# A change to a kernel

A Trainium2 kernel in raw Bass. Each change is traced through the code before it is run; then its result is given, and at the end why.

## The inputs

From the reference program:

~~~python
kernel_name = 'mk_adj_resnorm_d4_adj_256_d163e9'
~~~

The reference program's inputs, by name, type and shape:

~~~text
x: float32 [128, 64, 256]
adj: float32 [64, 64]
L0_gnn_W1: float32 [256, 128]
L0_gnn_b1: float32 [128]
L0_gnn_W2: float32 [128, 256]
L0_gnn_b2: float32 [256]
L1_gnn_Wg0: float32 [256, 256]
L1_gnn_bg0: float32 [256]
L1_gnn_Wg1: float32 [256, 256]
L1_gnn_bg1: float32 [256]
L1_gnn_Wih: float32 [4, 1024, 256]
L1_gnn_Whh: float32 [4, 1024, 256]
L1_gnn_bih: float32 [4, 1024]
L1_gnn_bhh: float32 [4, 1024]
L2_gnn_W1: float32 [512, 256]
L2_gnn_b1: float32 [512]
L2_gnn_g1: float32 [512]
L2_gnn_be1: float32 [512]
L2_gnn_W2: float32 [256, 512]
L2_gnn_b2: float32 [256]
L2_gnn_g2: float32 [256]
L2_gnn_be2: float32 [256]
L3_gnn_Wq: float32 [256, 128]
L3_gnn_bq: float32 [128]
L3_gnn_Wk: float32 [256, 128]
L3_gnn_bk: float32 [128]
L3_gnn_Wv: float32 [256, 128]
L3_gnn_bv: float32 [128]
L3_gnn_Wo: float32 [128, 256]
L3_gnn_bo: float32 [256]
L3_gnn_alpha: float32 []
L3_gnn_gamma: float32 []
~~~

## The kernel

This version passes the check below. Parts that the changes do not touch are left out, as marked.

~~~python
from contextlib import ExitStack
import concourse.bass as bass
import numpy as np
from concourse import mybir
F32, F32R = mybir.dt.float32, mybir.dt.float32r
ALU = mybir.AluOpType
ACT = mybir.ActivationFunctionType
AX_X = mybir.AxisListType.X
NODES = 64
LEAF = 16
LEAVES = NODES // LEAF
FIRST_SWEEPS = 24
# ... lines 13 to 17 left out
BATCH, WIDTH = 128, 256
TOKENS = BATCH * NODES
TILE = 128
TILES = 4
GROUP = TILE * TILES
GROUPS = TOKENS // GROUP
KD = WIDTH // 128
HID0 = 128
HID2 = 512
# ... lines 27 to 31 left out
def tables():
# ... lines 33 to 43 left out
        "step": np.tile(np.arange(128) > 63, (128, 1)),
# ... lines 45 to 57 left out
    at, parts, where = 0, [], {}
# ... lines 59 to 65 left out
class Stage(ExitStack):
# ... lines 67 to 69 left out
    def semaphore(self, name):
        self.semaphores.append(self.enter_context(self.nc.semaphore(name)))
        return self.semaphores[-1]
# ... lines 73 to 88 left out
def tridiagonalise(nc, ctx, t, sym, q, ps, diag, sub, sup):
    def sb(name, shape):
        return ctx.enter_context(nc.sbuf_tensor("td_" + name, shape, F32))
    def sem(name):
        return ctx.semaphore("td_" + name)
# ... lines 94 to 96 left out
        sb(name, [N, N]) for name in ("u_right", "u_minus", "next_old", "next_row", "next_right"))
# ... lines 98 to 102 left out
    S = {name: col[:, i:i + 1] for i, name in enumerate(names)}
# ... lines 104 to 110 left out
    with nc.Block() as block:
        @block.vector
        def _(dve):
# ... lines 114 to 130 left out
            def reflect(i):
# ... lines 132 to 137 left out
                dve.reciprocal(S["inv"], S["norm"]).then_inc(chain, done.one())
                dve.wait_ge(chain, done.n)
                ts(S["norm_twice"], S["norm2"], S["inv"], S["norm"], ALU.mult, ALU.add).then_inc(chain, done.one())
# ... lines 141 to 205 left out
        def _(act):
            def root():
                act.wait_ge(norm2_ready, 1)
                act.sem_clear(norm2_ready)
                act.activation(S["norm"], S["norm2"], ACT.Sqrt).then_inc(norm_ready, 1)
# ... lines 211 to 229 left out
def split_leaves(nc, ctx, t, ps, diag, sub, sup, leaf):
    def sb(name, shape):
        return ctx.enter_context(nc.sbuf_tensor("lf_" + name, shape, F32))
    N = NODES
    chain, cols_ready, rows_ready = (ctx.semaphore("lf_" + s)
# ... lines 235 to 244 left out
    with nc.Block() as block:
        @block.vector
        def _(dve):
# ... lines 248 to 259 left out
            dve.tensor_copy(leaf["norm"], most).then_inc(chain, done.one())
# ... lines 261 to 265 left out
            dve.tensor_scalar(tmp, abssup, t["cut"][:, :], diag, ALU.mult, ALU.subtract).then_inc(chain, done.one())
# ... lines 267 to 287 left out
            dve.tensor_scalar(leaf["turn"], leaf["qr"], 2.0, -1.0, ALU.mult, ALU.add).then_inc(chain, done.one())
# ... lines 289 to 323 left out
def sweep_leaves(nc, ctx, t, ps, leaf):
    N, L, n1 = NODES, LEAF, LEAF - 1
    def sb(name, shape):
        return ctx.enter_context(nc.sbuf_tensor("sw_" + name, shape, F32))
# ... lines 328 to 344 left out
    S = {name: one[:, i:i + 1] for i, name in enumerate(names1)}
    chain, r2_ready, r_ready, y_ready, n_ready, active_ready, total_ready, flag_ready, flag_used = (
        ctx.semaphore("sw_" + s) for s in ("chain", "r2_ready", "r_ready", "y_ready", "n_ready", "active_ready",
# ... lines 348 to 351 left out
    with nc.Block() as block:
        @block.vector
        def _(dve):
# ... lines 355 to 364 left out
            def rotate(part):
# ... lines 366 to 375 left out
                elif part == 3:
                    tt(B["q"][:, 0:n1], B["q1"][:, 0:n1], B["q2"][:, 0:n1], ALU.subtract).then_inc(chain, done.one())
                else:
                    tt(z, B["q"], B["fac"], ALU.mult).then_inc(chain, done.one())
            def sweep():
# ... lines 381 to 411 left out
                tt(B["st"][:, 0:n1], act15, B["t"][:, 0:n1], ALU.subtract).then_inc(chain, done.one())
# ... lines 413 to 423 left out
                ts(S["h"], S["dk"], S["dl"], 0.5, ALU.subtract, ALU.mult).then_inc(chain, done.one())
# ... lines 425 to 429 left out
                tt(S["df"], S["h"], leaf["turn"], ALU.mult).then_inc(chain, done.one())
# ... lines 431 to 435 left out
                tt(S["A"], S["a1"], S["a2"], ALU.is_equal).then_inc(chain, done.one())
                dve.wait_ge(chain, done.n)
                ts(S["g1"], S["A"], leaf["qr"], -2.0, ALU.max, ALU.mult).then_inc(chain, done.one())
                ts(S["g2"], S["A"], leaf["ql"], -2.0, ALU.max, ALU.mult).then_inc(chain, done.one())
# ... lines 440 to 449 left out
                ts(S["nsig"], S["e2"], S["rd"], S["dl"], ALU.mult, ALU.subtract).then_inc(chain, done.one())
# ... lines 451 to 492 left out
                stt(B["u"][:, 0:n1], B["gam"][:, 1:L], S["nsig"], d[:, 1:L], ALU.subtract,
                    ALU.subtract).then_inc(chain, done.one())
                tt(B["nd"][:, 0:n1], B["gam"][:, 0:n1], d[:, 0:n1], ALU.subtract).then_inc(chain, done.one())
                tt(B["nd2"][:, 0:n1], d[:, 1:L], B["gam"][:, 1:L], ALU.subtract).then_inc(chain, done.one())
# ... lines 497 to 565 left out
def merge(nc, ctx, t, ps, leaf, lam, zbig, level):
    N = NODES
    def sb(name, shape):
        return ctx.enter_context(nc.sbuf_tensor(f"mg{level}_" + name, shape, F32))
    couple, zT, s_sb = sb("couple", [N, N]), sb("zT", [N, N]), sb("s", [N, N])
    z, zz, act, drow, ok, t1, t2, rel, vec, junk, junk2, junk3, part = (
# ... lines 572 to 576 left out
    S = {name: one[:, i:i + 1] for i, name in enumerate(names1)}
    chain, couple_ready, z_ready, n2_ready, n_ready, vec_ready, s_ready, s_moved, new_ready, moving_ready, total_ready = (
        ctx.semaphore(f"mg{level}_" + s) for s in (
# ... lines 580 to 587 left out
    with nc.Block() as block:
        @block.vector
        def _(dve):
# ... lines 591 to 623 left out
            ts(part[:, :], act[:, :], S["actc"], None, ALU.mult).then_inc(chain, done.one())
# ... lines 625 to 637 left out
            ts(S["gap"], S["next"], lam, None, ALU.subtract).then_inc(chain, done.one())
# ... lines 639 to 645 left out
            ts(rel[:, :], drow[:, :], lam, None, ALU.subtract).then_inc(chain, done.one())
            ts(junk3[:, :], part[:, :], -BIG, BIG, ALU.mult, ALU.add).then_inc(chain, done.one())
            dve.wait_ge(chain, done.n)
            tt(rel[:, :], rel[:, :], part[:, :], ALU.mult).then_inc(chain, done.one())
# ... lines 650 to 652 left out
            ts(t1[:, :], rel[:, :], S["hgap"], None, ALU.subtract).then_inc(chain, done.one())
# ... lines 654 to 667 left out
            ts(t1[:, :], drow[:, :], lam, S["x"], ALU.subtract, ALU.subtract).then_inc(chain, done.one())
            dve.wait_ge(chain, done.n)
            tt(rel[:, :], t1[:, :], part[:, :], ALU.mult).then_inc(chain, done.one())
# ... lines 671 to 676 left out
            def newton():
                dve.sem_clear(chain)
                done.n = 0
                ts(t1[:, :], rel[:, :], S["root"], None, ALU.subtract).then_inc(chain, done.one())
# ... lines 681 to 704 left out
            tt(S["dz"], S["root"], S["old"], ALU.subtract).then_inc(chain, done.one())
# ... lines 706 to 720 left out
            ts(t1[:, :], rel[:, :], S["root"], None, ALU.subtract).then_inc(chain, done.one())
# ... lines 722 to 771 left out
def eigenvectors(nc, ctx, t, ps, sym, u2):
    N = NODES
    def sb(name, shape):
        return ctx.enter_context(nc.sbuf_tensor("eg_" + name, shape, F32))
# ... lines 776 to 786 left out
    spread_chain = ctx.semaphore("eg_spread")
# ... lines 788 to 799 left out
    chain, q_turned, q_moved, u_ready = (ctx.semaphore("eg_" + s)
# ... lines 801 to 820 left out
def prepare(nc, ctx, t, ps, m, adj, adjT, bg0, alpha, gamma, sym):
    N = NODES
    def sb(name, shape):
        return ctx.enter_context(nc.sbuf_tensor("pr_" + name, shape, F32))
# ... lines 825 to 828 left out
    chain, deg_ready, dinv_ready, cols_ready, rows_ready, half_ready = (
        ctx.semaphore("pr_" + s) for s in (
# ... lines 831 to 833 left out
    with nc.Block() as block:
# ... lines 835 to 849 left out
        def _(dve):
# ... lines 851 to 859 left out
            ts(c["deg"], c["outdeg"], c["indeg"], c["own"], ALU.add, ALU.subtract).then_inc(chain, done.one())
# ... lines 861 to 872 left out
            stt(lap[:, :], ident2[:, :], c["deg"], adj[:, :], ALU.mult, ALU.subtract).then_inc(chain, done.one())
            stt(lapT[:, :], ident2[:, :], c["deg"], adjT[:, :], ALU.mult, ALU.subtract).then_inc(chain, done.one())
# ... lines 875 to 887 left out
            tt(work[:, :], adjT[:, :], ident2[:, :], ALU.subtract).then_inc(chain, done.one())
# ... lines 889 to 895 left out
            ts(m["keep"][:, :], adj[:, :], 0.0, None, ALU.not_equal).then_inc(chain, done.one())
            dve.wait_ge(chain, done.n)
            ts(m["masked"][:, :], m["keep"][:, :], -MASKED, MASKED, ALU.mult, ALU.add).then_inc(chain, done.one())
            dve.wait_ge(chain, done.n)
def spread_vectors(nc, ctx, t, ps, m, u2):
    chain, turned, ready = (ctx.semaphore("sv_" + s) for s in ("chain", "turned", "ready"))
# ... lines 902 to 915 left out
class LayerNorm:
    def __init__(self, nc, ctx, name):
        def sb(n, shape):
            return ctx.enter_context(nc.sbuf_tensor(name + n, shape, F32))
# ... lines 920 to 923 left out
        self.chain, self.var_ready, self.rstd_ready, self.half_ready, self.powered, self.r_free, self.written = (
            ctx.semaphore(name + s) for s in (
# ... lines 926 to 954 left out
    def normalise(self, eng, out, vector=False):
        eng.wait_ge(self.rstd_ready, 1)
        eng.sem_clear(self.rstd_ready)
        eng.sem_clear(self.written)
        for i in range(TILES):
            if vector:
                eng.tensor_scalar(out[:, i, :], self.r[:, i, :], self.rstd[:, i, :], self.shift[:, i, :], ALU.mult,
                                  ALU.add).then_inc(self.written, 1)
            else:
                eng.activation(out[:, i, :], self.r[:, i, :], ACT.Identity, bias=self.shift[:, i, :],
                               scale=self.rstd[:, i, :]).then_inc(self.written, 1)
        eng.wait_ge(self.written, TILES)
        eng.sem_inc(self.r_free, 1)
def group(big, g):
    return big[:, :, bass.ds(g * GROUP, GROUP)]
def tiles(x, g):
    return x[:, bass.ds(g * TILES, TILES), :]
def spectral_and_mixing(nc, ctx, t, ps, m, w, x, residual, big):
    def sb(name, shape):
        return ctx.enter_context(nc.sbuf_tensor("s_" + name, shape, F32))
# ... lines 975 to 977 left out
    ln = LayerNorm(nc, ctx, "s_ln")
    (xin_ready, a0_ready, a0_moved, hid_ready, hid_moved, y_ready, y_moved, z_ready, x1_ready, x1_tostore, x1_stored,
     a1_ready, a1_moved, g_ready, g_summed, h1_ready, b_ready, b_moved, c_ready, c_summed, c_free, chain, xin_free,
     c_used, x1_written, z_free) = (
        ctx.semaphore("s_" + s) for s in (
# ... lines 983 to 988 left out
    with nc.Block() as block:
        @block.tensor
        def _(pe):
            def aggregate(src, mix, out, ready):
                for k in range(KD):
                    for i in range(TILES):
                        mm = pe.matmul(out[:, k, i * TILE:(i + 1) * TILE], src[:, i, k * 128:(k + 1) * 128], mix[:, :],
                                       start=True, stop=True)
                mm.then_inc(ready, 1)
# ... lines 998 to 1047 left out
            def step(layer0, second, third, ahead):
                if layer0:
                    hidden()
                if second:
                    pe.wait_ge(z_free, 1)
                    pe.sem_clear(z_free)
                if third:
                    conv2()
                if second:
                    a1()
                if layer0:
                    out0()
                if second:
                    conv1()
                if layer0:
                    back0(pair_in_use=third)
                if ahead:
                    a0()
                if second:
                    a2()
# ... lines 1068 to 1081 left out
        def _(act):
            def move(src, dst, taken, given, func=ACT.Copy, **more):
                act.wait_ge(taken, 1)
                act.sem_clear(taken)
                act.activation(dst, src, func, **more).then_inc(given, 1)
# ... lines 1087 to 1096 left out
            def relu2(g):
                act.wait_ge(c_summed, 1)
                act.sem_clear(c_summed)
                act.activation(group(big, g), h2sum[:, :, :], ACT.Relu).then_inc(c_used, 1)
            def step(g, layer0, second_group, third_group, ahead):
                if layer0:
                    relu0()
                if third_group:
                    relu2(g - 2)
                if second_group:
                    second()
                    relu1()
                if ahead:
                    first()
                if second_group:
                    third()
# ... lines 1113 to 1115 left out
            with act.Fori(2, GROUPS - 1) as g:
                step(g, True, True, True, True)
            step(GROUPS - 1, True, True, True, False)
            step(GROUPS, False, True, True, False)
            step(GROUPS + 1, False, False, True, False)
        @block.vector
        def _(dve):
# ... lines 1123 to 1127 left out
            def norm0(g):
                dve.wait_ge(z_ready, 1)
                dve.sem_clear(z_ready)
                ln.add(dve, Z, tiles(x, g))
                dve.sem_inc(z_free, 1)
                ln.statistics(dve)
                dve.wait_ge(x1_stored, 1)
                dve.sem_clear(x1_stored)
                ln.normalise(dve, x1, vector=True)
# ... lines 1137 to 1143 left out
            def bias2():
# ... lines 1145 to 1148 left out
                reps = GROUP // NODES
# ... lines 1150 to 1158 left out
            def step(g, layer0, second, third):
                if third:
                    bias2()
                if layer0:
                    bias0()
                if second:
                    bias1()
                if layer0:
                    norm0(g)
            dve.sem_inc(ln.r_free, 1)
# ... lines 1169 to 1171 left out
            with dve.Fori(2, GROUPS) as g:
                step(g, True, True, True)
            step(GROUPS, False, True, True)
            step(GROUPS + 1, False, False, True)
        @block.gpsimd
        def _(pool):
            def stage(g):
                pool.tensor_copy(xin[:, :, :], tiles(x, g)).then_inc(xin_ready, 1)
            ln.begin(pool)
            stage(0)
            with pool.Fori(0, GROUPS - 1) as g:
# ... lines 1183 to 1185 left out
                ln.power(pool)
            ln.power(pool)
        @block.sync
        def _(sp):
            sp.sem_inc(x1_stored, 1)
            with sp.Fori(0, GROUPS) as g:
# ... lines 1192 to 1198 left out
class Windows:
    def __init__(self, big, p):
        self.big, self.p = big, p
# ... lines 1202 to 1206 left out
    def nodes(self, k, u, step):
        flat = self.big[:, k, bass.ds(u * (self.batches * NODES), self.batches * NODES)]
# ... lines 1209 to 1215 left out
def lstm(nc, ctx, ps, big, sources, biases):
    def sb(name, shape):
        return ctx.enter_context(nc.sbuf_tensor("l_" + name, shape, F32))
    PARTS = HIGH, LOW = range(2)
    I, FG, G, O = range(4)
    MATRIX = KD * 4 * WIDTH
# ... lines 1222 to 1225 left out
    first_landed, raw_landed, raw_ready, raw_used = (
        ctx.semaphore("l_" + s) for s in ("first_landed", "raw_landed", "raw_ready", "raw_used"))
    gates_ready, banks_free, h_ready, gates_moved, c_ready, t_ready, act_chain, gates_used = (
        [ctx.semaphore(f"l_{s}{j}") for j in range(KD)] for s in (
            "gates_ready", "banks_free", "h_ready", "gates_moved", "c_ready", "t_ready", "act_chain", "gates_used"))
    nodes_ready, nodes_used = ([ctx.semaphore(f"l_{s}{i}") for i in range(2)] for s in ("nodes_ready", "nodes_used"))
    dve_chain, pool_chain, weights_ready = (
        ctx.semaphore("l_" + s) for s in ("dve_chain", "pool_chain", "weights_ready"))
    def high_of(eng, p, at, src):
        return eng.tensor_copy(weights[p % 2][:, HIGH, bass.ds(at, src.shape[1])].bitcast(F32R), src)
    def low_of(eng, p, at, src):
        high, low = (weights[p % 2][:, part, bass.ds(at, src.shape[1])] for part in PARTS)
        return eng.tensor_tensor(low.bitcast(F32R), src, high, ALU.subtract)
# ... lines 1239 to 1250 left out
    def high_nodes(eng, cut, k, u, step, slot):
        return eng.tensor_copy(cut.windows(nodes_in[:, slot, HIGH, k, :]).bitcast(F32R), cut.nodes(k, u, step))
    def low_nodes(eng, cut, k, u, step, slot):
        return eng.tensor_tensor(cut.windows(nodes_in[:, slot, LOW, k, :]).bitcast(F32R), cut.nodes(k, u, step),
                                 cut.windows(nodes_in[:, slot, HIGH, k, :]), ALU.subtract)
    def gate_order(step):
        return (I, G, O) if step == 0 else (I, G, FG, O)
    cuts = {p: Windows(big, p) for p in range(1, SKIPS + 1)}
    with nc.Block() as block:
        @block.sync
        def _(sp):
            for cut in cuts.values():
                p, rounds = cut.p, cut.rounds
                chunk = 2 * MATRIX // rounds
                if p < SKIPS:
                    if p == 1:
                        sp.sem_inc(raw_used, 1)
                    with sp.Fori(0, rounds) as r:
# ... lines 1269 to 1276 left out
        def _(pe):
            for cut in cuts.values():
# ... lines 1279 to 1283 left out
                def products(j, step, matrix, src, start, stop):
                    for gate in gate_order(step):
                        for k in range(KD):
                            at = matrix * MATRIX + (k * 4 + gate) * WIDTH + j * 128
                            for w_part, part in ((HIGH, HIGH), (HIGH, LOW), (LOW, HIGH)):
                                mm = pe.matmul(ps[:, 4 * j + gate, 0:n], w[:, w_part, at:at + 128].bitcast(F32R),
                                               src[:, part, k, 0:n].bitcast(F32R),
                                               start=start and k == 0 and w_part == part,
                                               stop=stop and k == KD - 1 and w_part == LOW)
                    return mm
                with pe.Fori(0, rounds):
                    for i in range(span * p):
                        step, slot = i % p, i % 2
                        pe.wait_ge(nodes_ready[slot], 1)
                        pe.sem_clear(nodes_ready[slot])
                        for j in range(KD):
                            pe.wait_ge(banks_free[j], 1)
                            pe.sem_clear(banks_free[j])
                            mm = products(j, step, 0, nodes_in[:, slot], True, step == 0)
# ... lines 1303 to 1311 left out
        def _(act):
            for cut in cuts.values():
# ... lines 1314 to 1318 left out
                with act.Fori(0, rounds):
                    for i in range(span * p):
                        for j in range(KD):
# ... lines 1322 to 1339 left out
                            act.activation(gates[:, j, G, 0:n], cell[:, j, 0:n], ACT.Tanh).then_inc(t_ready[j], 1)
        @block.vector
        def _(dve):
            for cut in cuts.values():
# ... lines 1344 to 1357 left out
                def new_state(u, step, j):
                    go, gt = gates[:, j, O, :], gates[:, j, G, :]
                    dve.wait_ge(t_ready[j], 1)
                    dve.sem_clear(t_ready[j])
# ... lines 1362 to 1367 left out
                    else:
                        high, low = (state[:, step % 2, part, j, 0:n] for part in PARTS)
# ... lines 1370 to 1374 left out
                        dve.tensor_tensor(low.bitcast(F32R), h_full[:, j, 0:n], high,
                                          ALU.subtract).then_inc(dve_chain, done.one())
# ... lines 1377 to 1390 left out
                    dve.sem_inc(nodes_ready[0], 1)
                with dve.Fori(0, rounds) as r:
                    for i in range(span * p):
                        for j in range(KD):
                            update_cell(i % p, j)
                            new_state(r * span + i // p, i % p, j)
        @block.gpsimd
        def _(pool):
            def split_nodes(cut, u, step, slot):
                pool.wait_ge(nodes_used[slot], 1)
                pool.sem_clear(nodes_used[slot])
                pool.sem_clear(pool_chain)
                done = Count()
                for k in range(KD):
                    high_nodes(pool, cut, k, u, step, slot).then_inc(pool_chain, done.one())
                pool.wait_ge(pool_chain, done.n)
                for k in range(KD):
                    low_nodes(pool, cut, k, u, step, slot).then_inc(pool_chain, done.one())
                pool.wait_ge(pool_chain, done.n)
                pool.sem_inc(nodes_ready[slot], 1)
            def split_round(cut, r, last=False):
                steps = cut.span * cut.p
                for i in range(1, steps + (0 if last else 1)):
                    split_nodes(cut, r * cut.span + i // cut.p, i % cut.p, i % 2)
                if cut.p < SKIPS:
                    if last:
                        split_nodes(cuts[cut.p + 1], 0, 0, 0)
                    chunk = 2 * MATRIX // cut.rounds
                    pool.wait_ge(raw_ready, 1)
                    pool.sem_clear(raw_ready)
                    pool.sem_clear(pool_chain)
                    high_of(pool, cut.p + 1, r * chunk, raw[:, 0:chunk]).then_inc(pool_chain, 1)
                    pool.wait_ge(pool_chain, 1)
                    low_of(pool, cut.p + 1, r * chunk, raw[:, 0:chunk]).then_inc(pool_chain, 1)
                    pool.wait_ge(pool_chain, 2)
                    pool.sem_inc(raw_used, 1)
            pool.sem_inc(nodes_used[1], 1)
            for cut in cuts.values():
                with pool.Fori(0, cut.rounds - 1) as r:
                    split_round(cut, r)
                split_round(cut, cut.rounds - 1, last=True)
                if cut.p < SKIPS:
                    pool.sem_inc(weights_ready, 1)
# ... lines 1434 to 1446 stand in the diff
        @block.tensor
        def _(pe):
            def turn():
                pe.wait_ge(h_moved, 1)
                pe.sem_clear(h_moved)
                for k in range(KD):
                    for i in range(TILES):
                        mm = pe.transpose(T[:, i, k * 128:(k + 1) * 128], h[:, k, i * TILE:(i + 1) * TILE],
                                          t["ident"][:, :])
                mm.then_inc(t_ready, 1)
            def aggregate():
                pe.wait_ge(x2_ready, 1)
                pe.sem_clear(x2_ready)
                for k in range(KD):
                    for i in range(TILES):
# ... lines 1462 to 1499 stand in the diff
                dve.wait_ge(x_back, 1)
                dve.sem_clear(x_back)
                dve.sem_inc(x_wanted, 1)
                dve.wait_ge(t_ready, 1)
                dve.sem_clear(t_ready)
# ... lines 1505 to 1515 stand in the diff
                dve.sem_clear(chain)
                done = Count()
                for c in range(FC2):
                    dve.bn_stats(stats[:, c, bass.ds(g, 1), :].rearrange("p a b -> p (a b)"),
# ... lines 1520 to 1532 stand in the diff
                pool.wait_ge(x2_tostore, 1)
                pool.sem_clear(x2_tostore)
                pool.tensor_copy(tiles(x, g), x2[:, :, :]).then_inc(x2_stored, 1)
            ln.begin(pool)
            pool.sem_inc(x2_stored, 1)
            ln.power(pool)
            with pool.Fori(1, GROUPS) as g:
                store(g - 1)
                ln.power(pool)
            store(GROUPS - 1)
        @block.sync
        def _(sp):
            with sp.Fori(0, GROUPS) as g:
                sp.dma_start(tiles(x, g), residual[bass.ds(g, 1)].rearrange("o p t d -> (o p) t d")).then_inc(x_landed, 16)
                sp.wait_ge(x_landed, 16)
                sp.sem_clear(x_landed)
                sp.sem_inc(x_back, 1)
                sp.wait_ge(x_wanted, 1)
                sp.sem_clear(x_wanted)
def batch_norm(nc, ctx, name, stats, chunks, bias, gain, shift, scale, offset):
    with Stage(nc) as own:
        def sb(n, shape):
            return own.enter_context(nc.sbuf_tensor(name + n, shape, F32))
        mv, var, half, mean, diff = (sb("mv", [128, chunks, 2]), sb("var", [128, chunks, 1]),
                                     sb("half", [128, chunks, 1]), sb("mean", [128, chunks]), sb("diff", [128, chunks]))
        chain, var_ready, power_ready, half_ready = (own.semaphore(name + s) for s in (
            "chain", "var_ready", "power_ready", "half_ready"))
        with nc.Block() as block:
            @block.vector
            def _(dve):
                done = Count()
                for c in range(chunks):
                    dve.bn_aggr(mv[:, c, :],
                                stats[:, c, :, :].rearrange("p g s -> p (g s)")).then_inc(chain, done.one())
                dve.wait_ge(chain, done.n)
                dve.tensor_tensor(mean[:, :], mv[:, :, 0], bias, ALU.add).then_inc(chain, done.one())
                dve.tensor_scalar(var[:, :, :], mv[:, :, 1:2], NORM_EPS, None, ALU.add).then_inc(var_ready, 1)
                dve.wait_ge(chain, done.n)
                dve.tensor_tensor(diff[:, :], bias, mean[:, :], ALU.subtract).then_inc(chain, done.one())
                dve.wait_ge(power_ready, 1)
                dve.tensor_tensor(scale, var[:, :, 0], gain, ALU.mult).then_inc(chain, done.one())
                dve.wait_ge(chain, done.n)
                dve.tensor_tensor(diff[:, :], diff[:, :], scale, ALU.mult).then_inc(chain, done.one())
# ... lines 1576 to 1584 left out
def split_weights(nc, ctx, raw, parts):
    chain = ctx.semaphore("sp_chain")
    with nc.Block() as block:
        @block.vector
        def _(dve):
            done = Count()
            for src, dst in zip(raw, parts):
                dve.tensor_copy(dst[:, 0, :].bitcast(F32R), src).then_inc(chain, done.one())
                dve.wait_ge(chain, done.n)
                dve.tensor_tensor(dst[:, 1, :].bitcast(F32R), src, dst[:, 0, :], ALU.subtract).then_inc(chain, done.one())
            dve.wait_ge(chain, done.n)
def normalised_products(nc, ctx, ps, w, big, scale, offset, stats):
    def sb(name, shape):
        return ctx.enter_context(nc.sbuf_tensor("n_" + name, shape, F32))
    PARTS = HIGH, LOW = range(2)
    agg, h, h_full = sb("agg", [128, 2, 2, KD, GROUP]), sb("h", [128, 2, FC2, GROUP]), sb("h_full", [128, FC2, GROUP])
    f_ready, h_ready, full_ready = ([ctx.semaphore(f"n_{s}{c}") for c in range(FC2)] for s in (
        "f_ready", "h_ready", "full_ready"))
    agg_ready = [ctx.semaphore(f"n_agg_ready{i}") for i in range(2)]
    o_ready, o_moved, o_seen, o_tostats, chain, act_chain = (ctx.semaphore("n_" + s) for s in (
        "o_ready", "o_moved", "o_seen", "o_tostats", "chain", "act_chain"))
    W, O = ps[:, 0:4, :], ps[:, 4:6, :]
    PASSES = ((HIGH, HIGH), (HIGH, LOW), (LOW, HIGH))
    with nc.Block() as block:
        @block.tensor
        def _(pe):
            def widen(slot):
                pe.wait_ge(agg_ready[slot], 1)
                pe.sem_clear(agg_ready[slot])
                for c in range(FC2):
                    for k in range(KD):
                        at = k * HID2 + c * 128
                        for w_part, part in PASSES:
                            mm = pe.matmul(W[:, c, :], w["w1"][:, w_part, at:at + 128].bitcast(F32R),
                                           agg[:, slot, part, k, :].bitcast(F32R),
                                           start=k == 0 and w_part == part, stop=k == KD - 1 and w_part == LOW)
                    mm.then_inc(f_ready[c], 1)
            def narrow():
                pe.wait_ge(o_moved, 1)
                pe.sem_clear(o_moved)
                for c in range(FC2):
                    pe.wait_ge(h_ready[c], 1)
                    pe.sem_clear(h_ready[c])
                    for j in range(KD):
                        at = c * WIDTH + j * 128
                        for w_part, part in PASSES:
                            mm = pe.matmul(O[:, j, :], w["w2"][:, w_part, at:at + 128].bitcast(F32R),
                                           h[:, part, c, :].bitcast(F32R),
                                           start=c == 0 and w_part == part, stop=c == FC2 - 1 and w_part == LOW)
                mm.then_inc(o_ready, 1)
            with pe.Fori(0, GROUPS // 2):
                for slot in range(2):
                    widen(slot)
                    narrow()
        @block.scalar
        def _(act):
            act.sem_inc(o_moved, 1)
            with act.Fori(0, GROUPS) as g:
                for c in range(FC2):
                    act.wait_ge(f_ready[c], 1)
                    act.sem_clear(f_ready[c])
                    act.activation(h[:, HIGH, c, :].bitcast(F32R), W[:, c, :], ACT.Relu, bias=offset[:, c:c + 1],
                                   scale=scale[:, c:c + 1])
                    act.activation(h_full[:, c, :], W[:, c, :], ACT.Relu, bias=offset[:, c:c + 1],
# ... lines 1649 to 1651 left out
                act.activation(group(big, g), O, ACT.Copy).then_inc(act_chain, 1)
# ... lines 1653 to 1659 left out
        def _(dve):
            def split(g, slot):
                dve.sem_clear(chain)
                dve.tensor_copy(agg[:, slot, HIGH].bitcast(F32R), group(big, g)).then_inc(chain, 1)
                dve.wait_ge(chain, 1)
                dve.tensor_tensor(agg[:, slot, LOW].bitcast(F32R), group(big, g), agg[:, slot, HIGH],
                                  ALU.subtract).then_inc(agg_ready[slot], 1)
            def step(g, slot, more=True):
                for c in range(FC2):
                    dve.wait_ge(full_ready[c], 1)
                    dve.sem_clear(full_ready[c])
                    dve.tensor_tensor(h[:, LOW, c, :].bitcast(F32R), h_full[:, c, :], h[:, HIGH, c, :],
                                      ALU.subtract).then_inc(h_ready[c], 1)
                if more:
                    split(g + 2, slot)
                dve.wait_ge(o_tostats, 1)
                dve.sem_clear(o_tostats)
                dve.sem_clear(chain)
                done = Count()
                for j in range(KD):
                    dve.bn_stats(stats[:, j, bass.ds(g, 1), :].rearrange("p a b -> p (a b)"),
                                 group(big, g)[:, j, :]).then_inc(chain, done.one())
                dve.wait_ge(chain, done.n)
                dve.sem_inc(o_seen, 1)
            dve.sem_inc(o_seen, 1)
            for slot in range(2):
                split(slot, slot)
            with dve.Fori(0, GROUPS // 2 - 1) as pair:
                for slot in range(2):
                    step(pair * 2 + slot, slot)
            for slot in range(2):
                step(GROUPS - 2 + slot, slot, more=False)
def attention(nc, ctx, t, ps, m, w, x, big, scale, offset, out):
    def sb(name, shape):
        return ctx.enter_context(nc.sbuf_tensor("a_" + name, shape, F32))
    def sems(names):
        return (ctx.semaphore("a_" + s) for s in names.split())
    h, x3, xT = sb("h", [128, KD, GROUP]), sb("x3", [128, TILES, WIDTH]), sb("xT", [128, KD, GROUP])
    q, k_, v = sb("q", [128, GROUP]), sb("k", [128, GROUP]), sb("v", [128, TILES, HEAD])
    s, s2, top, e, den, rden = (sb("s", [128, TILES, NODES]), sb("s2", [128, TILES, NODES]), sb("top", [128, TILES, 1]),
                                sb("e", [128, TILES, TILE]), sb("den", [128, TILES]), sb("rden", [128, 2, TILES]))
    eT, av, refined, xb = (sb("eT", [128, TILES, TILE]), sb("av", [128, GROUP]), sb("refined", [128, TILES, WIDTH]),
# ... lines 1702 to 1704 left out
    (h_moved, h_free, t_ready, x3_ready, x3_tostore, x3_stored, x3t_ready, xT_moved, q_ready, q_moved, v_ready, v_moved,
     s_ready, s_used, centred, e_ready, e_tosum, eT_ready, eT_moved, av_ready, av_moved, r_ready, r_moved, xb_ready,
     xb_used, f_ready, f_used, y_ready, y_free, written, chain, e_free, act_chain, pool_chain, t_used) = sems(
        "h_moved h_free t_ready x3_ready x3_tostore x3_stored x3t_ready xT_moved q_ready q_moved v_ready v_moved "
        "s_ready s_used centred e_ready e_tosum eT_ready eT_moved av_ready av_moved r_ready r_moved xb_ready "
        "xb_used f_ready f_used y_ready y_free written chain e_free act_chain pool_chain t_used")
    pairs = [ps[:, 2 * i:2 * i + 2, :] for i in range(4)]
    XT, R, T, F, QK = pairs[0], pairs[1], pairs[2], pairs[0], pairs[1]
    R, T, F = (pair.rearrange("p a (b n) -> p (a b) n", b=2) for pair in (R, T, F))
    Q, K, S = QK[:, 0, :], QK[:, 1, :], pairs[2][:, 0, 0:TILES * NODES].rearrange("p (a n) -> p a n", a=TILES)
# ... lines 1715 to 1719 left out
    with nc.Block() as block:
        @block.tensor
        def _(pe):
            def turn(pair_in_use):
                if pair_in_use:
                    pe.wait_ge(s_used, 1)
                    pe.sem_clear(s_used)
                pe.wait_ge(h_moved, 1)
                pe.sem_clear(h_moved)
                for k in range(KD):
                    for i in range(TILES):
                        mm = pe.transpose(T[:, i, k * 128:(k + 1) * 128], h[:, k, i * TILE:(i + 1) * TILE],
                                          t["ident"][:, :])
                mm.then_inc(t_ready, 1)
# ... lines 1734 to 1785 left out
            def finish():
# ... lines 1787 to 1790 left out
                mm.then_inc(f_ready, 1)
            def step(joins, projects, attends, ends, first=0):
                if projects:
                    turn_x3(pair_in_use=first > 2)
                if ends:
                    refine()
                if joins:
                    turn(pair_in_use=first > 1)
                if attends:
                    turn_e()
                if ends:
                    finish()
                if projects:
                    project_qk()
                if attends:
                    attend()
                if projects:
                    project_v()
                if joins:
                    pe.wait_ge(t_used, 1)
                    pe.sem_clear(t_used)
                if projects:
                    scores()
# ... lines 1814 to 1816 left out
            with pe.Fori(3, GROUPS):
# ... lines 1818 to 1822 left out
        def _(act):
            def move(src, dst, taken, given):
                act.wait_ge(taken, 1)
                act.sem_clear(taken)
                act.activation(dst, src, ACT.Copy).then_inc(given, 1)
            def fetch(g, first=False):
                if not first:
                    act.wait_ge(h_free, 1)
                    act.sem_clear(h_free)
                act.sem_clear(act_chain)
                for k in range(KD):
                    act.activation(h[:, k, :], group(big, g)[:, k, :], ACT.Identity, bias=offset[:, k:k + 1],
                                   scale=scale[:, k:k + 1]).then_inc(act_chain, 1)
                act.wait_ge(act_chain, KD)
                act.sem_inc(h_moved, 1)
# ... lines 1838 to 1860 left out
            def norm1():
                act.wait_ge(x3_stored, 1)
                act.sem_clear(x3_stored)
                ln1.normalise(act, x3)
                act.sem_inc(x3_ready, 1)
                act.sem_inc(x3_tostore, 1)
            def norm2():
                act.wait_ge(y_free, 1)
                act.sem_clear(y_free)
                ln2.normalise(act, y)
                act.sem_inc(y_ready, 1)
            def step(g, joins, projects, attends, ends, more=True):
                if projects:
                    move_xT()
                if attends:
                    exponentials()
                    move_e()
                if joins:
                    norm1()
                if projects:
                    move_qk()
                if attends:
                    move_av()
                if joins and more:
                    fetch(g + 1)
                if ends:
                    norm2()
# ... lines 1888 to 1902 left out
        def _(dve):
            def join(g):
                dve.wait_ge(t_ready, 1)
                dve.sem_clear(t_ready)
                ln1.add(dve, T, tiles(x, g))
                dve.sem_inc(h_free, 1)
# ... lines 1909 to 1915 left out
            def softmax():
# ... lines 1917 to 1924 left out
                dve.tensor_tensor(s2[:, :, :], s[:, :, :], m["keep"][:, None, :].to_broadcast(wide),
                                  ALU.mult).then_inc(chain, done.one())
# ... lines 1927 to 1932 left out
                dve.tensor_tensor(s[:, :, :], s2[:, :, :], top[:, :, :].to_broadcast(wide),
                                  ALU.subtract).then_inc(centred, 1)
# ... lines 1935 to 1956 left out
            def close(g):
                dve.wait_ge(f_ready, 1)
                dve.sem_clear(f_ready)
# ... lines 1960 to 1962 left out
            def step(g, joins, projects, attends, ends):
                if attends:
                    softmax()
                if ends:
                    move_refined()
                if joins:
                    join(g)
                if attends:
                    sums()
                if ends:
                    close(g - 3)
                if projects:
                    move_v()
# ... lines 1976 to 2026 left out
def kernel_body(nc, x_in, adj_in, adjT_in, tab_in, W, out, where):
    with Stage(nc) as ctx:
        def sb(name, shape, stack=ctx):
            return stack.enter_context(nc.sbuf_tensor(name, shape, F32))
        big = sb("big", [128, KD, TOKENS])
        residual = nc.dram_tensor("residual", (GROUPS, 128, TILES, WIDTH), F32, kind="Internal").ap()
        ps = ctx.enter_context(nc.psum_tensor("ps", [128, 8, 512], F32))
# ... lines 2034 to 2038 left out
        loaded = ctx.semaphore("loaded")
        x_loaded = ctx.semaphore("x_loaded")
        w_loaded = ctx.semaphore("w_loaded")
# ... lines 2042 to 2046 left out
        c, at = {}, 0
# ... lines 2048 to 2052 left out
        with Stage(nc) as first:
# ... lines 2054 to 2056 left out
            with nc.Block() as block:
                @block.sync
                def _(sp):
# ... lines 2060 to 2065 left out
                    sp.dma_start(bg0[:, :], W["L1_gnn_bg0"].partition_broadcast(128)).then_inc(loaded, 16)
                    for i, name in enumerate(("L3_gnn_alpha", "L3_gnn_gamma")):
                        sp.dma_start(scalars[:, i:i + 1], W[name].partition_broadcast(128)).then_inc(loaded, 16)
# ... lines 2069 to 2075 left out
                def _(act):
                    with nc.allow_non_contiguous_dma(reason="small biases"):
                        for name, src in (("b1", "L0_gnn_b1"), ("bg1", "L1_gnn_bg1"), ("b2_1", "L2_gnn_b1"),
# ... lines 2079 to 2081 left out
                            act.dma_start(c[name], W[src].rearrange("(c q) -> q c", q=128)).then_inc(w_loaded, 16)
                        for i, src in enumerate(("L1_gnn_bih", "L1_gnn_bhh")):
                            for p in range(SKIPS):
                                act.dma_start(biases2[:, i, p, :],
                                              W[src][p].rearrange("(c q) -> q c", q=128)).then_inc(w_loaded, 16)
# ... lines 2087 to 2089 left out
        with Stage(nc) as second:
            w = {"w1": sb("w1", [128, KD, HID0], second), "w2": sb("w2", [128, WIDTH], second),
                 "wg0": sb("wg0", [128, KD, WIDTH], second), "wg1": sb("wg1", [128, KD, WIDTH], second),
                 "b2": sb("b2", [128, WIDTH], second), "b1": c["b1"], "bg1": c["bg1"]}
            landed = second.semaphore("w0_landed")
            with nc.Block() as block:
                @block.sync
                def _(sp):
                    sp.dma_start(w["w1"][:, :, :], W["L0_gnn_W1"].rearrange("(k p) n -> p k n", p=128)).then_inc(landed, 16)
                    sp.dma_start(w["w2"][:, :], W["L0_gnn_W2"]).then_inc(landed, 16)
                    sp.dma_start(w["wg0"][:, :, :], W["L1_gnn_Wg0"].rearrange("(k p) n -> p k n", p=128)).then_inc(landed, 16)
                    sp.dma_start(w["wg1"][:, :, :], W["L1_gnn_Wg1"].rearrange("(k p) n -> p k n", p=128)).then_inc(landed, 16)
                    sp.dma_start(w["b2"][:, :], W["L0_gnn_b2"].partition_broadcast(128)).then_inc(landed, 16)
# ... lines 2103 to 2107 left out
        with Stage(nc) as third:
            bias_chain = third.semaphore("lstm_bias")
# ... lines 2110 to 2117 left out
        with Stage(nc) as fourth:
            w = {"w1t": sb("w1t", [128, KD, HID2], fourth), "w2t": sb("w2t", [128, FC2, WIDTH], fourth),
                 "w1": sb("w1_parts", [128, 2, KD * HID2], fourth), "w2": sb("w2_parts", [128, 2, FC2 * WIDTH], fourth)}
            stats1, stats2 = sb("stats1", [128, FC2, GROUPS, 6], fourth), sb("stats2", [128, KD, GROUPS, 6], fourth)
            landed = fourth.semaphore("w2_landed")
            with nc.Block() as block:
                @block.sync
                def _(sp):
                    sp.dma_start(w["w1t"][:, :, :], W["L2_gnn_W1T"].rearrange("(k p) n -> p k n", p=128)).then_inc(landed, 16)
                    sp.dma_start(w["w2t"][:, :, :], W["L2_gnn_W2T"].rearrange("(k p) n -> p k n", p=128)).then_inc(landed, 16)
# ... lines 2128 to 2134 left out
        with Stage(nc) as fifth:
# ... lines 2136 to 2138 left out
            landed = fifth.semaphore("w3_landed")
            with nc.Block() as block:
                @block.sync
                def _(sp):
                    for name in ("q", "k", "v"):
                        sp.dma_start(w["w" + name][:, :, :],
                                     W["L3_gnn_W" + name].rearrange("(k p) n -> p k n", p=128)).then_inc(landed, 16)
                    sp.dma_start(w["wo"][:, :], W["L3_gnn_Wo"]).then_inc(landed, 16)
                    sp.dma_start(w["bv"][:, :], W["L3_gnn_bv"].partition_broadcast(128)).then_inc(landed, 16)
                    sp.dma_start(w["bo"][:, :], W["L3_gnn_bo"].partition_broadcast(128)).then_inc(landed, 16)
# ... lines 2149 to 2158 left out
    both = np.stack([np.asarray(inputs[name]) for name in _LSTM]).reshape(2, SKIPS, 4 * WIDTH, KD, 128)
# ... lines 2160 to 2176 left out
~~~

## The check

Each version is built for the chip and then run in the instruction-level simulator with its race detector on. The run must end, and the outputs must be finite and agree with the reference within bounds. A version can fail by a data race, a semaphore race, a deadlock, NaN or inf, wrong values, a read of memory that it has not written, or a refusal by the build. The simulator fills memory that was never written with NaN and refuses most reads of bytes that still belong to an earlier tile. The race detector takes semaphore waits and drains, with what follows from them, as order. Queue order serves between TensorE's matmuls and transposes, except in the row-tile case below; on another engine it does not order a compute instruction's write after an earlier compute instruction's read, whatever the distance. It also counts as data races, when nothing orders them, two engines on one PSUM bank and 32-partition quadrant, reads included; two matmuls from different row tiles of one tiling mode into one bank and quadrant; and two Pool instructions in which different Q7 cores both read or both write the same 16 partitions, the cores being counted from each operand's start partition. A wait on an engine's compute instruction covers its earlier compute instructions. Most reads of SBUF or PSUM bytes last written under another tensor's name are refused, padding included.

## Change 1, to the kernel above

~~~diff
--- before.py
+++ after.py
@@ -1434,13 +1434,17 @@
 def join_and_aggregate(nc, ctx, t, ps, m, w, x, residual, big, stats):
     def sb(name, shape):
         return ctx.enter_context(nc.sbuf_tensor("j_" + name, shape, F32))
+    HIGH, LOW = range(2)
     h, x2 = sb("h", [128, KD, GROUP]), sb("x2", [128, TILES, WIDTH])
+    agg = sb("agg", [128, 2, 2, KD, GROUP])
     ln = LayerNorm(nc, ctx, "j_ln")
-    h_moved, t_ready, x2_ready, x2_tostore, x2_stored, a_ready, a_moved, f_ready, f_free = (
+    h_moved, t_ready, x2_ready, x2_tostore, x2_stored, a_ready, a_high, f_ready, f_free = (
         ctx.semaphore("j_" + s) for s in (
-            "h_moved", "t_ready", "x2_ready", "x2_tostore", "x2_stored", "a_ready", "a_moved", "f_ready", "f_free"))
+            "h_moved", "t_ready", "x2_ready", "x2_tostore", "x2_stored", "a_ready", "a_high", "f_ready", "f_free"))
     chain = ctx.semaphore("j_chain")
-    h_free, x_wanted, x_landed, x_back = (ctx.semaphore("j_" + s) for s in ("h_free", "x_wanted", "x_landed", "x_back"))
+    agg_ready = [ctx.semaphore(f"j_agg_ready{i}") for i in range(2)]
+    h_free, x_wanted, x_landed, x_back, a_kept = (
+        ctx.semaphore("j_" + s) for s in ("h_free", "x_wanted", "x_landed", "x_back", "a_kept"))
     T = ps[:, 0:2, :].rearrange("p a (b n) -> p (a b) n", b=2)
     A, W = ps[:, 2:4, :], ps[:, 4:8, :]
     with nc.Block() as block:
@@ -1462,38 +1466,64 @@
                         mm = pe.matmul(A[:, k, i * TILE:(i + 1) * TILE], x2[:, i, k * 128:(k + 1) * 128],
                                        m["hatT"][:, :], start=True, stop=True)
                 mm.then_inc(a_ready, 1)
-            def widen(g):
-                pe.wait_ge(a_moved, 1)
-                pe.sem_clear(a_moved)
+            def widen(slot):
+                pe.wait_ge(agg_ready[slot], 1)
+                pe.sem_clear(agg_ready[slot])
                 pe.wait_ge(f_free, 1)
                 pe.sem_clear(f_free)
                 for c in range(FC2):
                     for k in range(KD):
-                        mm = pe.matmul(W[:, c, :], w["w1t"][:, k, c * 128:(c + 1) * 128], group(big, g)[:, k, :],
-                                       start=k == 0, stop=k == KD - 1)
+                        at = k * HID2 + c * 128
+                        for w_part, part in ((HIGH, HIGH), (HIGH, LOW), (LOW, HIGH)):
+                            mm = pe.matmul(W[:, c, :], w["w1"][:, w_part, at:at + 128].bitcast(F32R),
+                                           agg[:, slot, part, k, :].bitcast(F32R),
+                                           start=k == 0 and w_part == part, stop=k == KD - 1 and w_part == LOW)
                 mm.then_inc(f_ready, 1)
-            turn()
-            with pe.Fori(1, GROUPS) as g:
-                aggregate()
-                turn()
-                widen(g - 1)
-            aggregate()
-            widen(GROUPS - 1)
+            def step(g, joins, aggregates, widens):
+                if joins:
+                    turn()
+                if aggregates:
+                    aggregate()
+                if widens:
+                    widen(g % 2)
+            for g in range(4):
+                step(g, True, g > 0, g > 1)
+            with pe.Fori(2, GROUPS // 2):
+                for i in range(2):
+                    step(i, True, True, True)
+            step(GROUPS, False, True, True)
+            step(GROUPS + 1, False, False, True)
         @block.scalar
         def _(act):
             def fetch(g):
                 act.activation(h[:, :, :], group(big, g), ACT.Copy).then_inc(h_moved, 1)
-            def keep(g):
+            def keep(g, slot):
                 act.wait_ge(a_ready, 1)
                 act.sem_clear(a_ready)
-                act.activation(group(big, g), A, ACT.Copy).then_inc(a_moved, 1)
+                act.activation(agg[:, slot, HIGH].bitcast(F32R), A, ACT.Copy).then_inc(a_high, 1)
+                act.activation(group(big, g), A, ACT.Copy).then_inc(a_kept, 1)
+            def step(g, slot, joins, more, aggregates):
+                if aggregates:
+                    keep(g - 1, slot)
+                if more:
+                    act.wait_ge(h_free, 1)
+                    act.sem_clear(h_free)
+                    fetch(g + 1)
+                if joins:
+                    act.wait_ge(x2_stored, 1)
+                    act.sem_clear(x2_stored)
+                    ln.normalise(act, x2)
+                    act.sem_inc(x2_ready, 1)
+                    act.sem_inc(x2_tostore, 1)
             fetch(0)
-            with act.Fori(1, GROUPS) as g:
-                act.wait_ge(h_free, 1)
-                act.sem_clear(h_free)
-                fetch(g)
-                keep(g - 1)
-            keep(GROUPS - 1)
+            for g in range(4):
+                step(g, (g + 1) % 2, True, True, g > 0)
+            with act.Fori(2, GROUPS // 2 - 1) as pair:
+                for i in range(2):
+                    step(pair * 2 + i, (i + 1) % 2, True, True, True)
+            step(GROUPS - 2, 1, True, True, True)
+            step(GROUPS - 1, 0, True, False, True)
+            step(GROUPS, 1, False, False, True)
         @block.vector
         def _(dve):
             def norm(g):
@@ -1505,11 +1535,13 @@
                 ln.add(dve, T, tiles(x, g))
                 dve.sem_inc(h_free, 1)
                 ln.statistics(dve)
-                dve.wait_ge(x2_stored, 1)
-                dve.sem_clear(x2_stored)
-                ln.normalise(dve, x2, vector=True)
-                dve.sem_inc(x2_ready, 1)
-                dve.sem_inc(x2_tostore, 1)
+            def low(slot):
+                dve.wait_ge(a_high, 1)
+                dve.sem_clear(a_high)
+                dve.wait_ge(a_kept, 1)
+                dve.sem_clear(a_kept)
+                dve.tensor_tensor(agg[:, slot, LOW].bitcast(F32R), A, agg[:, slot, HIGH],
+                                  ALU.subtract).then_inc(agg_ready[slot], 1)
             def measure(g):
                 dve.wait_ge(f_ready, 1)
                 dve.sem_clear(f_ready)
@@ -1520,13 +1552,23 @@
                                  W[:, c, :]).then_inc(chain, done.one())
                 dve.wait_ge(chain, done.n)
                 dve.sem_inc(f_free, 1)
+            def step(g, slot, joins, aggregates, measures):
+                if measures:
+                    measure(g - 3)
+                if joins:
+                    norm(g)
+                if aggregates:
+                    low(slot)
             dve.sem_inc(ln.r_free, 1)
             dve.sem_inc(f_free, 1)
-            norm(0)
-            with dve.Fori(1, GROUPS) as g:
-                norm(g)
-                measure(g - 1)
-            measure(GROUPS - 1)
+            for g in range(4):
+                step(g, (g + 1) % 2, True, g > 0, g > 2)
+            with dve.Fori(2, GROUPS // 2) as pair:
+                for i in range(2):
+                    step(pair * 2 + i, (i + 1) % 2, True, True, True)
+            step(GROUPS, 1, False, True, True)
+            for g in (GROUPS + 1, GROUPS + 2):
+                step(g, 0, False, False, True)
         @block.gpsimd
         def _(pool):
             def store(g):
~~~

### Trace

1. The hunks in order:
   - Set-up: adds `agg` [128,2,2,KD,512] and `agg_ready[0..1]`. `a_moved` becomes `a_high`, and `a_kept` is new. A stays `ps[:, 2:4, :]` (banks 2-3), W banks 4-7, T banks 0-1.
   - PE: `widen(slot)` makes three F32R passes over `w["w1"]` and `agg`. The order is now turn(g), aggregate(g-1), widen(g-2).
   - ACT: `keep` writes `agg` HIGH and `big`. The LayerNorm `normalise` into `x2` moves here, with its `x2_stored`, `x2_ready` and `x2_tostore` traffic.
   - DVE `norm`: loses `normalise`. New `low(slot)` reads A and `agg` HIGH and writes `agg` LOW.
   - DVE schedule: measure(g-3), norm(g), low(g-1).

2. Set-up and space. `agg` takes 2·2·2·512·4 = 16 KiB a partition. With `h` 4 KiB, `x2` 4 KiB and the LayerNorm row buffer of about 4 KiB, join holds near 28 KiB. `normalised_products`, in the same stage, holds `agg` 16, `h` 16 and `h_full` 8, or 40 KiB. Space closes on that larger sibling.

3. Trip counts, with GROUPS = 8192/512 = 16.
   - PE: turns are 4 + 6·2 = 16. Aggregates are 3 + 12 + 1 = 16. Widens are 2 + 12 + 2 = 16.
   - ACT: keeps are 3 from g=1..3, 10 from g=4..13, then g=14, 15, 16, so 16. Fetches are 0 to 15.
   - DVE: norms 16, lows 3 + 12 + 1 = 16, measures 1 + 12 + 1 + 2 = 16.
   - Slots: widen of group n uses (n+2)%2 = n%2, and keep and low of group g-1 use (g+1)%2. At g=14 the slot is 1 for group 13, and at g=16 it is 1 for group 15. All agree.

4. Weights. Does `w["w1"]` hold written bytes when join starts? It is allocated as `w1_parts` in the fourth stage and filled by `split_weights`. The place of that call among lines 2128 to 2134 is left out, so the question stays open and nothing is rested on it. The index `k * HID2 + c * 128` matches the one in the later `widen`. The products start each bank with `k == 0 and w_part == part`, true only for (HIGH, HIGH) at k=0, and the other five matmuls accumulate.

5. Liveness, middle trip g=5.
   - turn(5) needs fetch(5), issued in ACT step 4 after `h_free` of norm(4).
   - aggregate(4) needs normalise(4), also in ACT step 4, which needs the statistics of norm(4) and the pool's power.
   - widen(3) needs low(3) in DVE step 4, and `f_free` from measure(2) in DVE step 5. That measure needs widen(2) in PE step 4.
   - keep(4) in ACT step 5 needs aggregate(4) only.
   No cycle appears. At the tail, PE steps 16 and 17 wait for low(14), low(15), measure(13) and measure(14), all of which are issued.

6. Reuse of `agg`. keep(2), in ACT step 3, overwrites slot 0, last read by widen(0) in PE step 2. It waits `a_ready` of aggregate(2) in PE step 3, issued after widen(0). A wait on a PE matmul covers its earlier ones, so this closes.

7. Reuse of `x2`. normalise(1) overwrites `x2`, read by aggregate(0) and the pool's store(0). In ACT step 1, `act.wait_ge(a_ready, 1)` in keep(0) precedes it, and so does `x2_stored`. Closed.

8. Bank sharing inside one group. ACT reads A twice in keep, then DVE reads A in low. The second ACT read increments `a_kept`, and DVE waits both `a_high` and `a_kept`. The two readers of one group are apart.

9. Reuse of A across groups. aggregate(1) writes banks 2-3 again. What holds it behind the readers of group 0?
   - ACT: keep(0) opens ACT step 1. normalise(1) follows, and its `eng.wait_ge(self.written, TILES)` precedes `act.sem_inc(x2_ready, 1)`. The ACT reads are ordered.
   - DVE: low(0) reads A in DVE step 1, after norm(1).

10. PE's path to aggregate(1) is examined wait by wait.
   - PE step 2 runs turn(2), aggregate(1), widen(0).
   - turn(2) waits `h_moved` from fetch(2), behind `h_free` of norm(1). That increment precedes low(0) in DVE order.
   - aggregate(1) waits `x2_ready` from normalise(1), which waits `rstd_ready`. Parts of LayerNorm are left out, but on DVE the group-1 statistics are issued inside norm(1), before low(0). Pool's store(0) depends on normalise(0), again not on low(0).
   - The one signal that low(0) gives is `agg_ready[0]`. PE waits on it in widen(0), after aggregate(1) in the same step. Earlier PE work contains no widen at all.
   - The next DVE signals, from measure or norm(2), also come later than anything aggregate(1) needs.
   So nothing orders low(0)'s read of A before aggregate(1)'s write.

11. Does it close later in the run? For any g, aggregate(g-1) is preceded on PE by widen(g-3), which covers low(g-3) only. low(g-2) is uncovered every time. The former code had no DVE read of A, and ACT alone read it, so `x2_ready` had no DVE reader to cover. The Trainium skill's "PSUM — Partial Sum Buffer" page says two engines on one bank and quadrant at once collide and asks for a semaphore guard by bank. Here that guard is missing on banks 2-3, all four quadrants.

12. The same gap touches `a_high` and `a_kept`. keep(1) follows aggregate(1), which is not behind low(0), so its increments are unordered with low(0)'s waits and clears. This is a semaphore race too, but it needs aggregate(1) to complete first, so it is met after the unordered PSUM accesses.

13. Remaining places. `group(big, g-1)` is written by keep after fetch(g-1) read it, with turn and aggregate between them through `a_ready`. W is guarded by `f_free`. T is guarded by `h_free` and `h_moved`. These close.

14. Weighing. The first fault is the unordered pair of low(0)'s DVE read of A and aggregate(1)'s PE write of A, missing from the order on every schedule. The `a_high`/`a_kept` race comes behind it. The unseen place of `split_weights` is only a possibility. The forecast is a data race on PSUM banks 2-3.

Verdict before the run: it fails with a data race (chance of passing: 4 in 100).

### Result

The version failed with a data race.

~~~text
PsumBankConflict: PSUM bank conflict (core 0): PE WRITE(ps) and the earlier DVE READ(ps) both use PSUM bank 2, partitions 0-31, and nothing orders them: the earlier instruction is DVE instruction #7003 and engine PE is only synchronized with DVE instructions through #7002.
Prior Instruction I-7223 : DVE TensorTensor out=[dt.float32r@j_agg_set+1024:[[4096, 128], [1, 1024]]] in=[dt.float32@ps_set+1024:[[4096, 128], [1, 1024]], dt.float32@j_agg_set:[[4096, 128], [1, 1024]]] op=AluOpType.subtract  update:S[j_agg_ready0]++1
Current Instruction I-6717 :  PE Matmult out=[dt.float32@ps_set+1024:[[4096, 128], [1, 128]]] in=[dt.float32@m_hatT_set:[[128, 128], [1, 128]], dt.float32@j_x2_set:[[1024, 128], [1, 128]]] start_tensor_calc=True stop_tensor_calc=True tile_size=(128, 128) tile_position=(0, 0) 
~~~

## Trying a fix

Steps 9 to 11 of the trace found this: DVE #7003 is the subtract of `low(0)` reading A, and the unordered PE Matmult is `aggregate(1)` on bank 2. PE needs its `agg_ready` wait before `aggregate()`; that existing signal also covers the `a_high` and `a_kept` clears of step 12.

~~~diff
--- before.py
+++ after.py
@@ -1468,6 +1468,4 @@
                 mm.then_inc(a_ready, 1)
             def widen(slot):
-                pe.wait_ge(agg_ready[slot], 1)
-                pe.sem_clear(agg_ready[slot])
                 pe.wait_ge(f_free, 1)
                 pe.sem_clear(f_free)
@@ -1483,4 +1481,7 @@
                 if joins:
                     turn()
+                if widens:
+                    pe.wait_ge(agg_ready[g % 2], 1)
+                    pe.sem_clear(agg_ready[g % 2])
                 if aggregates:
                     aggregate()
~~~

Aggregate(g-1) now follows low(g-2), so banks 2-3 and both handshake semaphores are ordered. Low(g-2) needs only keep(g-2) and norm(g-1), both from the step before, so no cycle arises. All 16 waits match 16 increments, and space is unchanged. The remaining risk is the left-out place of `split_weights` and the left-out parts of LayerNorm, which could hide a second fault. Chance of passing: 86 in 100.

The patched version passed the check.

The run bears out that PE's `agg_ready` wait, placed before `aggregate()`, gives the missing order; it was not run on a chip. The patch cures the fault and gives up the overlap of aggregate(g-1) with low(g-2), which one A buffer cannot allow while `low` reads A. "needs only keep(g-2) and norm(g-1)" is false: on DVE measure(g-4) also comes first, on widen(g-4) of an earlier PE step, still without a cycle. The group numbers are likely, not printed.

## Why change 1 failed

The deciding rule is in the message and on the Trainium skill's PSUM page: two engines on one bank and quadrant need an order. Before the change ACT was the sole reader of A, and `a_moved` gave the order: `keep(g - 1)` raised it with its read of A, and PE waited for it in `widen(g - 1)`, ahead of the next `aggregate()`. The change moves the matching wait, now on `agg_ready`, to `widen(g - 2)`, behind that `aggregate()`. A chip can be harmed too. If the accesses overlap, that page gives `PSUM_COLLISION` and wrong read data. If the matmul lands first, `low` subtracts from another group's A (not run).

The trace in hindsight. The forecast was right. Step 10 decided it by listing PE's waits before aggregate(1) and finding `agg_ready[0]` behind it; step 11 extended it to later trips. Step 10 leaned on left-out LayerNorm lines, and step 2 on an unseen call placement and an unprinted LayerNorm buffer size. Step 4 left the place of `split_weights` open and rested nothing on it. The pass settles the doubts about space and about `w["w1"]`. Step 12's second fault, on `a_high` and `a_kept`, was not reported. The patched version lacks it: keep(1) follows aggregate(1), which now waits for the `agg_ready[0]` that low(0) gives after its clears.

To carry over. When a change gives a PSUM buffer a reader on another engine, follow every wait the next writer passes and check that one proves that read complete, as an increment on the read or on a later compute instruction of its engine does; a ready signal awaited only behind the rewrite does not protect that read.
